# A change to a kernel

A Trainium2 kernel in raw Bass. Each change is traced through the code before it is run; then its result is given, and at the end why.

## The inputs

The reference program's inputs, by name, type and shape:

~~~text
x: float32 [128, 32, 256]
itok_B_1_198: int32 [128]
itok_Bx257_0_4111: int32 [128, 257]
itok_B_37_3939: int32 [128]
L0_cond_weights: float32 [200, 32, 32]
L1_cond_Wq: float32 [256, 256]
L1_cond_Wk: float32 [128, 256]
L1_cond_Wv: float32 [128, 256]
L1_cond_Wo: float32 [256, 256]
L1_cond_q_norm_scale: float32 [32]
L1_cond_k_norm_scale: float32 [32]
L1_cond_k_blocks: float32 [4112, 4, 16, 32]
L1_cond_v_blocks: float32 [4112, 4, 16, 32]
~~~

## The kernel

This version passes the check below. Parts that the changes do not touch are left out, as marked.

~~~python
import numpy as np
import concourse.bass as bass
from concourse import mybir
from contextlib import ExitStack
F32 = mybir.dt.float32
I32 = mybir.dt.int32
ALU = mybir.AluOpType
ACT = mybir.ActivationFunctionType
AX = mybir.AxisListType
P = 128
B, T, D = 128, 32, 256
H, G, HD = 8, 4, 32
H2 = H // G
HALF = HD // 2
BLOCK, WINDOW = 16, 128
NBLK = 257
CACHE = 16 * NBLK
CONDS = 200
EPS = 1e-6
THETA = 10000.0
SCALE = 256.0 ** (-0.5)
BW = G * BLOCK * HD
TOK = G * HD
TPS = P // T
NT = B // TPS
NG = NT // 2
SLOTS = 11
PADDED = 16
BACK = WINDOW // BLOCK
WR = 3
KEYS = SLOTS * BLOCK
CH = KEYS // 2
NW = WR * B
SKIP = 65536.0
BIG = float(2.0 ** 100)
HUGE = 3.0e38
TWO_PI_A, TWO_PI_B = 6.28125, 0.0019350051879882812
TWO_PI_C = float(2 * np.pi - TWO_PI_A - TWO_PI_B)
ROUND = float(1.5 * 2 ** 23)
PI_IN = 3.1415925
def constants():
# ... lines 42 to 44 left out
    row = lambda a: np.tile(np.asarray(a, np.float64).reshape(1, -1), (P, 1))
# ... lines 46 to 70 left out
def build(nc, at, x, cond, table, kv_lens, l0_w, wq, wk, wv, wo, q_scale, k_scale, k_blocks, v_blocks, consts, out):
    with ExitStack() as ctx:
        def sb(name, cols, dt=F32):
            return ctx.enter_context(nc.sbuf_tensor(name, [P, cols], dt))
        def sem(name):
            return ctx.enter_context(nc.semaphore(name))
        l0_rows = nc.dram_tensor("l0_rows", (B, T * HD), F32, kind="Internal").ap()
        new_kv = nc.dram_tensor("new_kv", (B * T, 2 * TOK), F32, kind="Internal").ap()
        upd = [nc.dram_tensor(n, (NW, BW), F32, kind="Internal").ap() for n in ("updated_k", "updated_v")]
        X = sb("x_res", NT * D)
        Q = sb("q_rows", NT * D)
        CST = sb("consts", consts.shape[1])
        WO_T = sb("wo_t", H2 * D)
        RSTD_Q = sb("rstd_q", NT * H)
        small = sb("small", 520)
        ints = sb("ints", 120, I32)
        ARENA = sb("arena", 31744)
        def c(name, a=0, b=None):
            s, n = at[name]
            return CST[:, s + a:s + (n if b is None else b)]
# ... lines 91 to 93 left out
        def cut(n):
            s = used[0]
            used[0] += n
            return small[:, s:s + n]
# ... lines 98 to 107 left out
        def icut(n):
            s = n_cols[0]
            n_cols[0] += n
            return ints[:, s:s + n]
# ... lines 112 to 114 left out
        def region(s, n):
            return ARENA[:, s:s + n]
        BASE = [[region(4096 * j + 2048 * kv, BW) for kv in range(2)] for j in range(WR)]
        W_RAW = region(0, 1536).rearrange("p (o d) -> p o d", d=D)
        TBL_I = ARENA[:, 1536:1536 + NBLK].bitcast(I32)
        TBL = region(1536 + NBLK, NBLK)
        ANG = [region(2050 + 512 * i, NT * HALF) for i in range(3)]
        EQ = region(3586, WR * NW)
        JUNK = region(4738, NW)
        ROWS = region(5122, 512)
        CAND = region(5634, WR * BLOCK * B).rearrange("p (o j b) -> p o j b", j=WR, b=B)
        DIAG = region(11778, 512)
        MATCHES = region(5634, SLOTS * NW)
        LHS = [region(5634 + 4224 + P * i, P) for i in range(2)]
        R0 = 12288
        MERGE = [region(R0 + 4096 * j, BLOCK * 2 * TOK) for j in range(WR)]
        ROW = region(R0, NT * 2 * TOK).rearrange("p (j c) -> p j c", c=2 * TOK)
        A1 = R0 + 8192
        L0_W = region(A1, NT * HD).rearrange("p (j d) -> p j d", d=HD)
        W_DIAG = [region(A1 + 1024 + P * i, P) for i in range(2)]
        W_QKV = region(A1 + 1280, 2 * 512).rearrange("p (c n) -> p c n", c=2)
        X1S = [region(A1 + 2304 + D * i, D) for i in range(2)]
        X1T = [region(A1 + 2816 + D * i, D) for i in range(2)]
        SQ, TA, TB = (region(24576 + 1024 * i, 1024) for i in range(3))
        TABS = [region(27648 + 1024 * i, NT * HD).rearrange("p (j d) -> p j d", d=HD) for i in range(4)]
        COS_Q, SIN_Q, COS_K, SIN_K = TABS
        KG = [region(2048 * i, BW) for i in range(2)]
        VG = [region(4096 + 2048 * i, BW) for i in range(2)]
        KT = [region(8192 + 2048 * i, BW) for i in range(2)]
        VT = [region(12288 + 2048 * i, BW) for i in range(2)]
        PR = [region(16384 + H * KEYS * i, H * KEYS).rearrange("p (h k) -> p h k", k=KEYS) for i in range(2)]
        PT = [region(19200 + 2048 * i, 2048) for i in range(2)]
        VR = [region(23296 + 1024 * i, 1024) for i in range(2)]
        QD = [region(25344 + 1024 * i, 1024).rearrange("p (h n) -> p h n", n=P) for i in range(2)]
        AT = [region(27392 + D * i, D) for i in range(2)]
        RB = region(27904, D)
        Y = [region(28160 + D * i, D) for i in range(2)]
        R32 = [region(28672 + D * i, D) for i in range(2)]
        QS = [region(29184 + D * i, D) for i in range(2)]
        MASK = [region(29696 + KEYS * i, KEYS) for i in range(2)]
        LOWER = region(30048, KEYS)
        NMAX = [region(30224 + H * i, H) for i in range(2)]
        SUMS = [region(30240 + H * i, H) for i in range(2)]
        PS = [ctx.enter_context(nc.psum_tensor(f"bank{i}", [P, 512], F32)) for i in range(8)]
        consts_in, ints_in, w_in, gain_in, l0_got, l0_kept, l0_in = (sem(n) for n in (
            "consts_in", "ints_in", "w_in", "gain_in", "l0_got", "l0_kept", "l0_in"))
        x_in, cond_in = sem("x_in"), sem("cond_in")
        dve_step, pool_step, act_step = sem("dve_step"), sem("pool_step"), sem("act_step")
# ... lines 163 to 166 left out
        turned, kept_w, angles, sines, cosines, gains, tables = (sem(n) for n in (
            "turned", "kept_w", "angles", "sines", "cosines", "gains", "tables"))
# ... lines 169 to 178 left out
        k_in = [sem(f"k_in{i}") for i in range(2)]
        v_in = [sem(f"v_in{i}") for i in range(2)]
        kt_set, vt_set, q_scaled, qd_set, mask_set = (sem(n) for n in (
            "kt_set", "vt_set", "q_scaled", "qd_set", "mask_set"))
        scored, masked, probs, p_turned, p_kept, v_turned, v_kept = (sem(n) for n in (
            "scored", "masked", "probs", "p_turned", "p_kept", "v_turned", "v_kept"))
        r_set, r_spread, r_kept, summed_o, o_scaled, y_done, y_set = (sem(n) for n in (
            "r_set", "r_spread", "r_kept", "summed_o", "o_scaled", "y_done", "y_set"))
        y_sent = [sem(f"y_sent{i}") for i in range(2)]
        KC, KN = 4, NT // 4
        QC, QN = 8, NT // 8
        block = ctx.enter_context(nc.Block())
        @block.sync
        def _(sp):
            sp.dma_start(kv_i, kv_lens.rearrange("(b o) -> b o", o=1)).then_inc(ints_in, 16)
            sp.dma_start(TBL_I, table).then_inc(ints_in, 16)
            sp.dma_start(CST[:, :], consts).then_inc(consts_in, 16)
            sp.dma_start(W_RAW[:, 0:2, :], wq.rearrange("(o p) d -> p o d", p=P)).then_inc(w_in, 16)
            sp.dma_start(W_RAW[:, 2, :], wk).then_inc(w_in, 16)
            sp.dma_start(W_RAW[:, 3, :], wv).then_inc(w_in, 16)
            for o in range(2):
                for e in range(H2):
                    sp.dma_start(W_RAW[:, 4 + o, P * e:P * (e + 1)].rearrange("p (g d) -> p g d", d=HD),
                                 wo[P * o:P * (o + 1), :].rearrange("p (g e d) -> p e g d", e=H2, d=HD)[:, e]).then_inc(w_in, 16)
            sp.dma_start(qk_gain[:, 0:HD], q_scale.rearrange("(o d) -> o d", o=1).to_broadcast([P, HD])).then_inc(gain_in, 16)
            sp.dma_start(qk_gain[:, 2 * HD:3 * HD], k_scale.rearrange("(o d) -> o d", o=1).to_broadcast([P, HD])).then_inc(gain_in, 16)
            sp.wait_ge(l0_got, 16)
            sp.dma_start(l0_rows, Q[:, 0:T * HD]).then_inc(l0_kept, 16)
            x_tiles = x.rearrange("(j s) c t -> (s c) j t", s=TPS)
            for n in range(2):
                sp.dma_start(x3[:, 16 * n:16 * n + 16, :], x_tiles[:, 16 * n:16 * n + 16, :]).then_inc(x_in, 16)
            sp.wait_ge(l0_kept, 16)
            sp.dma_start(L0_W, l0_rows.rearrange("(j s) (c d) -> (s c) j d", s=TPS, d=HD)).then_inc(l0_in, 16)
            for n in range(KC):
                sp.wait_ge(k_roped, n + 1)
                sp.dma_start(new_kv.rearrange("(j p) c -> p j c", p=P)[:, KN * n:KN * (n + 1), :],
                             ROW[:, KN * n:KN * (n + 1), :]).then_inc(kv_stored, 16)
            for j in range(WR):
                sp.wait_ge(merged_k, j + 1)
                sp.dma_start(upd[0][P * j:P * (j + 1), :], BASE[j][0]).then_inc(upd_stored, 16)
                sp.wait_ge(merged_v, j + 1)
                sp.dma_start(upd[1][P * j:P * (j + 1), :], BASE[j][1]).then_inc(upd_stored, 16)
            out_tiles = out.rearrange("(j s) c t -> j (s c) t", s=TPS)
            with sp.Fori(0, NG) as g:
                for b2 in range(2):
                    sp.wait_ge(y_set, 2 * g + b2 + 1)
                    sp.dma_start(out_tiles[bass.ds(2 * g + b2, 1)].rearrange("o p t -> p (o t)"),
                                 Y[b2]).then_inc(y_sent[b2], 16)
            for b2 in range(2):
                sp.wait_ge(y_sent[b2], 16 * NG)
        @block.gpsimd
        def _(pool):
            steps = [0]
            def link(ins):
                steps[0] += 1
                ins.then_inc(pool_step, 1)
                pool.wait_ge(pool_step, steps[0])
# ... lines 236 to 244 left out
            def w_diag(j, slot):
                pool.tensor_tensor(W_DIAG[slot].rearrange("p (s d) -> p s d", s=TPS),
                                   L0_W[:, bass.ds(j, 1), :].to_broadcast([P, TPS, HD]),
                                   c("same_quadrant").rearrange("p (s d) -> p s d", s=TPS),
                                   ALU.mult).then_inc(w_diag_set, 1)
# ... lines 250 to 291 left out
            for j in range(WR):
                for kv, cache in enumerate((k_blocks, v_blocks)):
                    pool.indirect_dma_start(BASE[j][kv], None, cache.rearrange("n g o d -> n (g o d)"),
                                            bass.IndirectOffsetOnAxis(base_idx[:, j:j + 1], 0),
                                            bounds_check=CACHE - 1, oob_is_err=False).then_inc(base_in[j], 16)
            pool.wait_ge(kv_stored, 16 * KC)
            for j in range(WR):
                pool.wait_ge(laid_k, j + 1)
                pool.wait_ge(laid_v, j + 1)
                for o in range(BLOCK):
                    pool.indirect_dma_start(MERGE[j][:, 2 * TOK * o:2 * TOK * (o + 1)], None, new_kv,
                                            bass.IndirectOffsetOnAxis(win_idx[:, BLOCK * j + o:BLOCK * j + o + 1], 0),
                                            bounds_check=B * T - 1, oob_is_err=False).then_inc(won_in[j], 16)
            pool.wait_ge(upd_stored, 16 * 2 * WR)
            for i in range(2):
                pool.memset(KG[i], 0.0).then_inc(cleared, 1)
                pool.memset(VG[i], 0.0).then_inc(cleared, 1)
            pool.wait_ge(cleared, 4)
            def gather(g):
                for buf, got, cache in ((KG, k_in, k_blocks), (VG, v_in, v_blocks)):
                    pool.indirect_dma_start(buf[g % 2], None, cache.rearrange("n g o d -> n (g o d)"),
                                            bass.IndirectOffsetOnAxis(idx_cache[:, g:g + 1], 0),
                                            bounds_check=CACHE - 1, oob_is_err=False).then_inc(got[g % 2], 16)
                for buf, got, new in ((KG, k_in, upd[0]), (VG, v_in, upd[1])):
                    pool.wait_ge(got[g % 2], 32 * (g // 2) + 16)
                    pool.indirect_dma_start(buf[g % 2], None, new,
                                            bass.IndirectOffsetOnAxis(idx_upd[:, g:g + 1], 0),
                                            bounds_check=NW - 1, oob_is_err=False).then_inc(got[g % 2], 16)
            gather(0)
            gather(1)
            pool.wait_ge(q_rstd, QC)
            for n in range(NT):
                if n >= 2:
                    pool.wait_ge(qd_set, n - 1)
                pool.tensor_tensor(QS[n % 2].rearrange("p (h d) -> p h d", d=HD),
                                   q3[:, n, :].rearrange("p (h d) -> p h d", d=HD),
                                   RSTD_Q[:, H * n:H * (n + 1)].unsqueeze(2).to_broadcast([P, H, HD]),
                                   ALU.mult).then_inc(q_scaled, 1)
                if n % 2 == 1 and n // 2 + 2 < NG:
                    pool.wait_ge(kt_set, n // 2 + 1)
                    pool.wait_ge(vt_set, n // 2 + 1)
                    gather(n // 2 + 2)
        @block.vector
        def _(dve):
            steps = [0]
            def link(ins):
                steps[0] += 1
                ins.then_inc(dve_step, 1)
                dve.wait_ge(dve_step, steps[0])
            dve.wait_ge(ints_in, 32)
# ... lines 342 to 358 left out
            for j in range(WR):
                dve.tensor_scalar(DIAG[:, B * j:B * (j + 1)], c("ident"), blk[:, BACK + j:BACK + j + 1], None,
                                  ALU.mult).then_inc(diag_set, 1)
            dve.tensor_scalar(DIAG[:, NW:NW + B], c("ident"), r_f, None, ALU.mult).then_inc(diag_set, 1)
            dve.tensor_copy(base_idx, blk[:, BACK:BACK + WR]).then_inc(base_set, 1)
            dve.wait_ge(spread_ps, 1)
# ... lines 365 to 449 left out
            with dve.Fori(0, QC) as n:
# ... lines 451 to 454 left out
                dve.wait_ge(q_squared, n + 1)
                dve.tensor_reduce(ss, SQ.rearrange("p (h d) -> p h d", d=HD), AX.X, ALU.add).then_inc(q_summed, 1)
                dve.tensor_tensor(ta, qt, COS_Q[:, tiles, :].unsqueeze(2).to_broadcast(wide), ALU.mult).then_inc(dve_step, 1)
                for half in range(2):
                    dve.tensor_tensor(tb[:, :, :, HALF * half:HALF * (half + 1)],
# ... lines 460 to 462 left out
                dve.wait_ge(dve_step, base + 4 * n + 3)
                dve.tensor_tensor(qt, ta, tb, ALU.add).then_inc(dve_step, 1)
                dve.wait_ge(q_root, n + 1)
                dve.reciprocal(RSTD_Q[:, bass.ds(QN * H * n, QN * H)], sd).then_inc(q_rstd, 1)
                dve.wait_ge(dve_step, base + 4 * n + 4)
            steps[0] = base + 4 * QC
# ... lines 469 to 473 left out
            dve.wait_ge(upd_stored, 16 * 2 * WR)
            for b2 in range(2):
                link(dve.memset(QD[b2], 0.0))
            def by_key(buf):
                return buf.rearrange("p (g k o) -> p g o k", g=G, o=BLOCK)
            def turn_k(g, p):
                dve.wait_ge(k_in[p], 16 * (g - p) + 32)
                dve.transpose(by_key(KT[p]), KG[p].rearrange("p (g o d) -> p g o d", g=G, d=HD)).then_inc(kt_set, 1)
            def turn_v(g, p):
                dve.wait_ge(v_in[p], 16 * (g - p) + 32)
                dve.transpose(by_key(VT[p]), VG[p].rearrange("p (g o d) -> p g o d", g=G, d=HD)).then_inc(vt_set, 1)
            unit = dve.alloc_register("units_scored")
            dve.reg_mov(unit, 0)
            def spread_q(n, b2):
                dve.wait_ge(q_scaled, n + 1)
                for rg in range(TPS):
                    ins = dve.transpose(QD[b2][T * rg:T * (rg + 1), :, T * rg:T * (rg + 1)],
                                        QS[b2][T * rg:T * (rg + 1), :].rearrange("p (h d) -> p h d", d=HD))
                ins.then_inc(qd_set, 1)
            def mask(n, b2):
                dve.tensor_scalar(LOWER, c("neg_dist"), lo[:, bass.ds(n, 1)], 0.0, ALU.add, ALU.max).then_inc(mask_set, 1)
                dve.wait_ge(mask_set, 2 * n + 1)
                dve.scalar_tensor_tensor(MASK[b2], c("dist"), hi[:, bass.ds(n, 1)], LOWER, ALU.subtract, ALU.max).then_inc(mask_set, 1)
            def lower(n, b2, g):
                dve.wait_ge(mask_set, 2 * n + 2)
                dve.reg_add(unit, unit, 1)
                dve.wait_ge(upd_stored, 16 * 2 * WR)
                dve.wait_ge(scored, unit)
                for h2 in range(H2):
                    h = H2 * g + h2
                    dve.tensor_tensor_reduce(out=PR[b2][:, h, :], in0=PS[g % 2][:, KEYS * h2:KEYS * (h2 + 1)],
                                             in1=MASK[b2], scale=1.0, scalar=HUGE, op0=ALU.add, op1=ALU.min,
                                             accum_out=NMAX[b2][:, h:h + 1]).then_inc(masked, 1)
            def invert(n, b2):
                dve.wait_ge(probs, 8 * n + 8)
                dve.reciprocal(R32[b2].rearrange("p (e g d) -> p e g d", e=H2, g=G),
                               SUMS[b2].rearrange("p (g e) -> p e g", e=H2).unsqueeze(3)
                               .to_broadcast([P, H2, G, HD])).then_inc(r_set, 1)
            def scale_o(n, b2):
                dve.wait_ge(summed_o, n + 1)
                dve.wait_ge(r_kept, n + 1)
                dve.tensor_tensor(AT[b2], PS[5][:, D * b2:D * (b2 + 1)], RB, ALU.mult).then_inc(o_scaled, 1)
            def add_res(n, b2, sent):
                dve.wait_ge(y_done, n + 1)
                if sent is not None:
                    dve.wait_ge(y_sent[b2], sent)
                dve.tensor_tensor(Y[b2], PS[7][:, D * b2:D * (b2 + 1)],
                                  X[:, bass.ds(D * n, D)], ALU.add).then_inc(y_set, 1)
            def tiles4(i, first=False, last=False):
                for m in range(4):
                    n, b2, p = 4 * i + m, m % 2, m // 2
                    g = 2 * i + p
                    lower(n, b2, 0)
                    if not (first and m < 2):
                        add_res(n - 2, b2, None if first and m < 4 else 16 * (2 * i + p - 1))
                    if not (last and m == 3):
                        spread_q(n + 1, 1 - b2)
                        mask(n + 1, 1 - b2)
                    lower(n, b2, 1)
                    if not (first and m == 0):
                        invert(n - 1, 1 - b2)
                    if not (last and p == 1):
                        (turn_k, turn_v)[b2](g + 1, 1 - p)
                    lower(n, b2, 2)
                    lower(n, b2, 3)
                    if not (first and m == 0):
                        scale_o(n - 1, 1 - b2)
            turn_k(0, 0)
            turn_v(0, 0)
            spread_q(0, 0)
            mask(0, 0)
            tiles4(0, first=True)
            with dve.Fori(1, NT // 4 - 1) as i:
                tiles4(i)
            tiles4(NT // 4 - 1, last=True)
            add_res(NT - 2, 0, 16 * (NG - 1))
            invert(NT - 1, 1)
            scale_o(NT - 1, 1)
            add_res(NT - 1, 1, 16 * (NG - 1))
        @block.scalar
        def _(act):
            for n in range(3):
                act.wait_ge(turned, n + 1)
                if n < 2:
                    act.activation(W_QKV[:, n, :], PS[n][:, :], ACT.Copy).then_inc(kept_w, 1)
                else:
                    act.activation(WO_T[:, :], PS[2][:, :], ACT.Copy).then_inc(kept_w, 1)
            act.wait_ge(rows_ps, 1)
            act.activation(ROWS, PS[7][:, :], ACT.Copy).then_inc(rows_set, 1)
            act.wait_ge(angles, 1)
            act.activation(ANG[1], ANG[0], ACT.Sin).then_inc(sines, 1)
            act.activation(ANG[2], ANG[0], ACT.Sin, scale=0.5).then_inc(sines, 1)
            def x1(j, slot):
                act.wait_ge(l0_done, j + 1)
                act.activation(X1S[slot], PS[slot][:, 0:D], ACT.Copy).then_inc(x1_set, 1)
                act.activation(X[:, bass.ds(D * j, D)], PS[slot][:, 0:D], ACT.Copy).then_inc(x1_set, 1)
            def turned_x1(j, slot):
                act.wait_ge(x1_turned, j + 1)
                act.activation(X1T[slot], PS[2 + slot][:, 0:D], ACT.Copy).then_inc(x1t_set, 1)
            def keep_qkv(j, slot):
                act.wait_ge(qkv_done, j + 1)
                act.activation(ROW[:, bass.ds(j, 1), :].rearrange("p o c -> p (o c)"), PS[4 + slot][:, D:2 * D], ACT.Copy).then_inc(kv_kept, 1)
                act.activation(Q[:, bass.ds(D * j, D)], PS[4 + slot][:, 0:D], ACT.Copy).then_inc(act_step, 1)
            def root(n, done, got):
                act.wait_ge(got, n + 1)
                act.activation(sd, ss, ACT.Sqrt, bias=c("eps"), scale=1.0 / HD).then_inc(done, 1)
            def chunk(k, last=False):
                for u in range(KN):
                    j, slot = KN * k + u, u % 2
                    turned_x1(j, slot)
                    if not (last and u == KN - 1):
                        x1(j + 1, 1 - slot)
                    keep_qkv(j, slot)
# ... lines 587 to 594 left out
            for j in range(WR):
                act.wait_ge(base_in[j], 32)
                act.activation(MERGE[j].rearrange("p (o c) -> p o c", o=BLOCK)[:, :, 0:TOK]
                               .rearrange("p o (g d) -> p g o d", g=G),
                               BASE[j][0].rearrange("p (g o d) -> p g o d", g=G, o=BLOCK), ACT.Copy).then_inc(laid_k, 1)
            act.wait_ge(act_step, NT)
            def square_q(n):
                act.activation(SQ, Q[:, bass.ds(QN * D * n, QN * D)], ACT.Square).then_inc(q_squared, 1)
            square_q(0)
            with act.Fori(0, QC - 1) as n:
# ... lines 605 to 607 left out
            for j in range(WR):
                act.wait_ge(won_in[j], 16 * BLOCK)
                act.activation(BASE[j][0].rearrange("p (g o d) -> p g o d", g=G, o=BLOCK),
                               MERGE[j].rearrange("p (o c) -> p o c", o=BLOCK)[:, :, 0:TOK]
                               .rearrange("p o (g d) -> p g o d", g=G), ACT.Copy).then_inc(merged_k, 1)
            def exps(n, b2, g):
                for h2 in range(H2):
                    h = H2 * g + h2
                    act.wait_ge(masked, 8 * n + h + 1)
                    act.activation(PR[b2][:, h, :], PR[b2][:, h, :], ACT.Exp, bias=NMAX[b2][:, h:h + 1], scale=-1.0,
                                   accum_out=SUMS[b2][:, h:h + 1]).then_inc(probs, 1)
            def keep_p(n, b2, g):
                act.wait_ge(p_turned, 4 * n + g + 1)
                act.activation(PT[b2][0:CH, 512 * g:512 * (g + 1)], PS[2 + g % 2][0:CH, :], ACT.Copy).then_inc(p_kept, 1)
            def keep_v(n, b2, ch):
                act.wait_ge(v_turned, 2 * n + ch + 1)
                act.activation(VR[b2][0:CH, 512 * ch:512 * (ch + 1)], PS[4][0:CH, :], ACT.Copy).then_inc(v_kept, 1)
            def keep_r(n):
                act.wait_ge(r_spread, n + 1)
                act.activation(RB, PS[6][:, 0:D], ACT.Copy).then_inc(r_kept, 1)
            def tiles4(i, first=False):
                for m in range(4):
                    n, b2 = 4 * i + m, m % 2
                    exps(n, b2, 0)
                    if not (first and m == 0):
                        keep_p(n - 1, 1 - b2, 3)
                    keep_v(n, b2, 0)
                    exps(n, b2, 1)
                    keep_v(n, b2, 1)
                    keep_p(n, b2, 0)
                    exps(n, b2, 2)
                    exps(n, b2, 3)
                    if not (first and m == 0):
                        keep_r(n - 1)
                    keep_p(n, b2, 1)
                    keep_p(n, b2, 2)
            tiles4(0, first=True)
            with act.Fori(1, NT // 4) as i:
                tiles4(i)
            keep_p(NT - 1, 1, 3)
            keep_r(NT - 1)
        @block.tensor
        def _(pe):
            ident = c("ident")
            pe.wait_ge(consts_in, 16)
            pe.wait_ge(w_in, 16 * 7)
            for half in range(2):
                for o in range(4):
                    ins = pe.transpose(PS[half][:, P * o:P * (o + 1)], W_RAW[:, o, P * half:P * (half + 1)], ident)
                ins.then_inc(turned, 1)
            for e in range(H2):
                for o in range(2):
                    ins = pe.transpose(PS[2][:, D * e + P * o:D * e + P * (o + 1)],
                                       W_RAW[:, 4 + o, P * e:P * (e + 1)], ident)
            ins.then_inc(turned, 1)
            pe.wait_ge(spread_rhs, 2)
            pe.matmul(PS[6][:, 0:2 * NT], c("token_of_seq"), by_tile, start=True, stop=True).then_inc(spread_ps, 1)
            pe.wait_ge(diag_set, 4)
            pe.matmul(PS[7][:, :], c("ones"), DIAG, start=True, stop=True).then_inc(rows_ps, 1)
            def layer0(j, slot):
                pe.wait_ge(w_diag_set, j + 1)
                pe.matmul(PS[slot][:, 0:D], W_DIAG[slot], X[:, bass.ds(D * j, D)], start=True, stop=True).then_inc(l0_done, 1)
            def turn(j, slot):
                pe.wait_ge(x1_set, 2 * j + 2)
                for half in range(2):
                    ins = pe.transpose(PS[2 + slot][:, P * half:P * (half + 1)], X1S[slot][:, P * half:P * (half + 1)], ident)
                ins.then_inc(x1_turned, 1)
            def project(j, slot):
                pe.wait_ge(x1t_set, j + 1)
                for half in range(2):
                    ins = pe.matmul(PS[4 + slot][:, :], X1T[slot][:, P * half:P * (half + 1)], W_QKV[:, half, :],
                                    start=(half == 0), stop=(half == 1))
                ins.then_inc(qkv_done, 1)
            pe.wait_ge(x_in, 32)
            pe.wait_ge(kept_w, 3)
# ... lines 683 to 694 left out
            for i in range(2):
                ins = pe.matmul(PS[6][:, NG * i:NG * (i + 1)], LHS[i], c("in_group"), start=True, stop=True)
            ins.then_inc(idx_ps, 1)
            def keys_of(buf, g, b2):
                return buf[:, 512 * g + 256 * b2:512 * g + 256 * b2 + KEYS]
            def turn_v(n, b2, p, ch):
                for g in range(G):
                    ins = pe.transpose(PS[4][0:CH, P * g:P * (g + 1)],
                                       keys_of(VT[p], g, b2)[:, CH * ch:CH * (ch + 1)], ident)
                ins.then_inc(v_turned, 1)
            def turn_p(n, b2, g):
                pe.wait_ge(probs, 8 * n + 2 * g + 2)
                for ch in range(2):
                    for h2 in range(H2):
                        at_ = P * (H2 * ch + h2)
                        ins = pe.transpose(PS[2 + g % 2][0:CH, at_:at_ + P],
                                           PR[b2][:, H2 * g + h2, CH * ch:CH * (ch + 1)], ident)
                ins.then_inc(p_turned, 1)
            def attend(n, b2):
                pe.wait_ge(p_kept, 4 * n + 4)
                pe.wait_ge(v_kept, 2 * n + 2)
                o_ps = PS[5][:, D * b2:D * (b2 + 1)].rearrange("p (e t) -> p e t", e=H2)
                for rg in range(TPS):
                    for ch in range(2):
                        for g in range(G):
                            ins = pe.matmul(
                                o_ps[HD * g:HD * (g + 1), :, T * rg:T * (rg + 1)],
                                VR[b2][0:CH, 512 * ch + P * g + HD * rg:512 * ch + P * g + HD * (rg + 1)],
                                PT[b2][0:CH, 512 * g + 256 * ch:512 * g + 256 * (ch + 1)]
                                .rearrange("p (e t) -> p e t", e=H2)[:, :, T * rg:T * (rg + 1)],
                                start=(ch == 0), stop=(ch == 1), tile_position=(0, HD * g), skip_group_check=True)
                ins.then_inc(summed_o, 1)
            def spread_r(n, b2):
                pe.wait_ge(r_set, n + 1)
                for e in range(H2):
                    ins = pe.matmul(PS[6][:, P * e:P * (e + 1)], R32[b2][:, P * e:P * (e + 1)], ident, start=True, stop=True)
                ins.then_inc(r_spread, 1)
            def project_o(n, b2):
                pe.wait_ge(o_scaled, n + 1)
                for e in range(H2):
                    ins = pe.matmul(PS[7][:, D * b2:D * (b2 + 1)], AT[b2][:, P * e:P * (e + 1)], WO_T[:, D * e:D * (e + 1)],
                                    start=(e == 0), stop=(e == H2 - 1))
                ins.then_inc(y_done, 1)
            def tiles4(i, first=False):
                for m in range(4):
                    n, b2, p = 4 * i + m, m % 2, m // 2
                    if b2 == 0:
                        pe.wait_ge(kt_set, 2 * i + p + 1)
                    before = not (first and m == 0)
                    pe.wait_ge(qd_set, n + 1)
                    for g in range(G):
                        if g >= 2:
                            pe.wait_ge(masked, 8 * n + 2 * (g - 1))
                        elif before:
                            pe.wait_ge(masked, 8 * n + 2 * (g - 1))
                        for h2 in range(H2):
                            ins = pe.matmul(PS[g % 2][:, KEYS * h2:KEYS * (h2 + 1)], QD[b2][:, H2 * g + h2, :],
                                            keys_of(KT[p], g, b2), start=True, stop=True)
                        ins.then_inc(scored, 1)
                        if g == 1:
                            if b2 == 0:
                                pe.wait_ge(vt_set, 2 * i + p + 1)
                            turn_v(n, b2, p, 0)
                            if before:
                                pe.wait_ge(p_kept, 4 * n - 2)
                                turn_p(n - 1, 1 - b2, 3)
                        if g == 2:
                            pe.wait_ge(v_kept, 2 * n + 1)
                            turn_v(n, b2, p, 1)
                            if before:
                                pe.wait_ge(p_kept, 4 * n - 1)
                            turn_p(n, b2, 0)
                    if before:
                        attend(n - 1, 1 - b2)
                        spread_r(n - 1, 1 - b2)
                        pe.wait_ge(p_kept, 4 * n)
                    turn_p(n, b2, 1)
                    pe.wait_ge(p_kept, 4 * n + 1)
                    turn_p(n, b2, 2)
                    if before:
                        project_o(n - 1, 1 - b2)
            tiles4(0, first=True)
            with pe.Fori(1, NT // 4) as i:
                tiles4(i)
            pe.wait_ge(p_kept, 4 * NT - 2)
            turn_p(NT - 1, 1, 3)
            attend(NT - 1, 1)
            spread_r(NT - 1, 1)
            project_o(NT - 1, 1)
def kernel(x, itok_B_1_198, itok_Bx257_0_4111, itok_B_37_3939, L0_cond_weights, L1_cond_Wq, L1_cond_Wk, L1_cond_Wv,
           L1_cond_Wo, L1_cond_q_norm_scale, L1_cond_k_norm_scale, L1_cond_k_blocks, L1_cond_v_blocks):
    import concourse.bacc as bacc
    from concourse.bass_utils import run_bass_kernel_spmd
    nc = bacc.Bacc("TRN2", target_bir_lowering=False, num_devices=1)
    table, at = constants()
    ins = {
        "x": x, "cond": itok_B_1_198, "table": itok_Bx257_0_4111, "kv_lens": itok_B_37_3939, "l0_w": L0_cond_weights,
        "wq": L1_cond_Wq, "wk": L1_cond_Wk, "wv": L1_cond_Wv, "wo": L1_cond_Wo,
        "q_scale": L1_cond_q_norm_scale, "k_scale": L1_cond_k_norm_scale,
        "k_blocks": L1_cond_k_blocks, "v_blocks": L1_cond_v_blocks, "consts": table,
    }
    arrays = {f"in_{n}": np.ascontiguousarray(a) for n, a in ins.items()}
    aps = {n: nc.dram_tensor(f"in_{n}", a.shape, mybir.dt.from_np(a.dtype), kind="ExternalInput").ap()
           for n, a in ((k[3:], v) for k, v in arrays.items())}
    out = nc.dram_tensor("out", (B, T, D), F32, kind="ExternalOutput").ap()
    build(nc, at, out=out, **aps)
    return run_bass_kernel_spmd(nc, [arrays], core_ids=[0]).results[0]["out"]
~~~

## The check

Each version is built for the chip and then run in the instruction-level simulator with its race detector on. The run must end, and the outputs must be finite and agree with the reference within bounds. A version can fail by a data race, a semaphore race, a deadlock, NaN or inf, wrong values, a read of memory that it has not written, or a refusal by the build. The simulator fills memory that was never written with NaN and refuses most reads of bytes that still belong to an earlier tile.

## Change 1, to the kernel above

~~~diff
--- before.py
+++ after.py
@@ -156,6 +156,8 @@
         NMAX = [region(30224 + H * i, H) for i in range(2)]
         SUMS = [region(30240 + H * i, H) for i in range(2)]
         PS = [ctx.enter_context(nc.psum_tensor(f"bank{i}", [P, 512], F32)) for i in range(8)]
+        R_PS = [PS[2 + e][:, H2 * KEYS:H2 * KEYS + P] for e in range(H2)]
+        O_PS, Y_PS = PS[7][:, 0:D], PS[7][:, D:2 * D]
         consts_in, ints_in, w_in, gain_in, l0_got, l0_kept, l0_in = (sem(n) for n in (
             "consts_in", "ints_in", "w_in", "gain_in", "l0_got", "l0_kept", "l0_in"))
         x_in, cond_in = sem("x_in"), sem("cond_in")
@@ -182,8 +184,8 @@
             "kt_set", "vt_set", "q_scaled", "qd_set", "mask_set"))
         scored, masked, probs, p_turned, p_kept, v_turned, v_kept = (sem(n) for n in (
             "scored", "masked", "probs", "p_turned", "p_kept", "v_turned", "v_kept"))
-        r_set, r_spread, r_kept, summed_o, o_scaled, y_done, y_set = (sem(n) for n in (
-            "r_set", "r_spread", "r_kept", "summed_o", "o_scaled", "y_done", "y_set"))
+        inverted, r_set, r_spread, r_kept, summed_o, o_scaled, y_done, y_set = (sem(n) for n in (
+            "inverted", "r_set", "r_spread", "r_kept", "summed_o", "o_scaled", "y_done", "y_set"))
         y_sent = [sem(f"y_sent{i}") for i in range(2)]
         KC, KN = 4, NT // 4
         QC, QN = 8, NT // 8
@@ -328,8 +330,8 @@
                                    RSTD_Q[:, H * n:H * (n + 1)].unsqueeze(2).to_broadcast([P, H, HD]),
                                    ALU.mult).then_inc(q_scaled, 1)
                 if n % 2 == 1 and n // 2 + 2 < NG:
-                    pool.wait_ge(kt_set, n // 2 + 1)
-                    pool.wait_ge(vt_set, n // 2 + 1)
+                    pool.wait_ge(kt_set, n + 1)
+                    pool.wait_ge(vt_set, n + 1)
                     gather(n // 2 + 2)
         @block.vector
         def _(dve):
@@ -474,14 +476,11 @@
             dve.wait_ge(upd_stored, 16 * 2 * WR)
             for b2 in range(2):
                 link(dve.memset(QD[b2], 0.0))
-            def by_key(buf):
-                return buf.rearrange("p (g k o) -> p g o k", g=G, o=BLOCK)
-            def turn_k(g, p):
-                dve.wait_ge(k_in[p], 16 * (g - p) + 32)
-                dve.transpose(by_key(KT[p]), KG[p].rearrange("p (g o d) -> p g o d", g=G, d=HD)).then_inc(kt_set, 1)
-            def turn_v(g, p):
-                dve.wait_ge(v_in[p], 16 * (g - p) + 32)
-                dve.transpose(by_key(VT[p]), VG[p].rearrange("p (g o d) -> p g o d", g=G, d=HD)).then_inc(vt_set, 1)
+            def turn(buf, turned, got, done, g, p, half):
+                dve.wait_ge(got[p], 16 * (g - p) + 32)
+                cols = slice(BW // 2 * half, BW // 2 * (half + 1))
+                dve.transpose(turned[p][:, cols].rearrange("p (g k o) -> p g o k", g=G // 2, o=BLOCK),
+                              buf[p][:, cols].rearrange("p (g o d) -> p g o d", g=G // 2, d=HD)).then_inc(done, 1)
             unit = dve.alloc_register("units_scored")
             dve.reg_mov(unit, 0)
             def spread_q(n, b2):
@@ -501,55 +500,67 @@
                 dve.wait_ge(scored, unit)
                 for h2 in range(H2):
                     h = H2 * g + h2
-                    dve.tensor_tensor_reduce(out=PR[b2][:, h, :], in0=PS[g % 2][:, KEYS * h2:KEYS * (h2 + 1)],
+                    dve.tensor_tensor_reduce(out=PR[b2][:, h, :], in0=PS[g][:, KEYS * h2:KEYS * (h2 + 1)],
                                              in1=MASK[b2], scale=1.0, scalar=HUGE, op0=ALU.add, op1=ALU.min,
                                              accum_out=NMAX[b2][:, h:h + 1]).then_inc(masked, 1)
             def invert(n, b2):
                 dve.wait_ge(probs, 8 * n + 8)
-                dve.reciprocal(R32[b2].rearrange("p (e g d) -> p e g d", e=H2, g=G),
-                               SUMS[b2].rearrange("p (g e) -> p e g", e=H2).unsqueeze(3)
-                               .to_broadcast([P, H2, G, HD])).then_inc(r_set, 1)
+                dve.reciprocal(SUMS[b2], SUMS[b2]).then_inc(inverted, 1)
+                dve.wait_ge(inverted, n + 1)
+                dve.tensor_copy(R32[b2].rearrange("p (e g d) -> p e g d", e=H2, g=G),
+                                SUMS[b2].rearrange("p (g e) -> p e g", e=H2).unsqueeze(3)
+                                .to_broadcast([P, H2, G, HD])).then_inc(r_set, 1)
             def scale_o(n, b2):
                 dve.wait_ge(summed_o, n + 1)
-                dve.wait_ge(r_kept, n + 1)
-                dve.tensor_tensor(AT[b2], PS[5][:, D * b2:D * (b2 + 1)], RB, ALU.mult).then_inc(o_scaled, 1)
+                dve.wait_ge(r_kept, 2 * n + 2)
+                dve.tensor_tensor(AT[b2], O_PS, RB, ALU.mult).then_inc(o_scaled, 1)
             def add_res(n, b2, sent):
                 dve.wait_ge(y_done, n + 1)
                 if sent is not None:
                     dve.wait_ge(y_sent[b2], sent)
-                dve.tensor_tensor(Y[b2], PS[7][:, D * b2:D * (b2 + 1)],
-                                  X[:, bass.ds(D * n, D)], ALU.add).then_inc(y_set, 1)
-            def tiles4(i, first=False, last=False):
-                for m in range(4):
-                    n, b2, p = 4 * i + m, m % 2, m // 2
-                    g = 2 * i + p
+                dve.tensor_tensor(Y[b2], Y_PS, X[:, bass.ds(D * n, D)], ALU.add).then_inc(y_set, 1)
+            def stage(n, m, i):
+                b2, p, loop = m % 2, m // 2 % 2, not isinstance(n, int)
+                new, prev, old = loop or n < NT, loop or 1 <= n <= NT, loop or n >= 2
+                g = 2 * i + p
+                more = loop or (g + 1 < NG if new else False)
+                if new:
                     lower(n, b2, 0)
-                    if not (first and m < 2):
-                        add_res(n - 2, b2, None if first and m < 4 else 16 * (2 * i + p - 1))
-                    if not (last and m == 3):
-                        spread_q(n + 1, 1 - b2)
-                        mask(n + 1, 1 - b2)
+                if loop or n >= 3:
+                    sent = 16 * (g - 2 if b2 == 0 else g - 1)
+                    add_res(n - 3, 1 - b2, sent if loop or n >= 5 else None)
+                if loop or n + 1 < NT:
+                    spread_q(n + 1, 1 - b2)
+                if new:
                     lower(n, b2, 1)
-                    if not (first and m == 0):
-                        invert(n - 1, 1 - b2)
-                    if not (last and p == 1):
-                        (turn_k, turn_v)[b2](g + 1, 1 - p)
+                if loop or n + 1 < NT:
+                    mask(n + 1, 1 - b2)
+                if prev:
+                    invert(n - 1, 1 - b2)
+                turn_args = ((KG, KT, k_in, kt_set), (VG, VT, v_in, vt_set))[b2]
+                if more:
+                    turn(*turn_args, g + 1, 1 - p, 0)
+                if new:
                     lower(n, b2, 2)
+                if old:
+                    scale_o(n - 2, b2)
+                if new:
                     lower(n, b2, 3)
-                    if not (first and m == 0):
-                        scale_o(n - 1, 1 - b2)
-            turn_k(0, 0)
-            turn_v(0, 0)
+                if more:
+                    turn(*turn_args, g + 1, 1 - p, 1)
+            for half in range(2):
+                turn(KG, KT, k_in, kt_set, 0, 0, half)
+            for half in range(2):
+                turn(VG, VT, v_in, vt_set, 0, 0, half)
             spread_q(0, 0)
             mask(0, 0)
-            tiles4(0, first=True)
+            for n in range(4):
+                stage(n, n, 0)
             with dve.Fori(1, NT // 4 - 1) as i:
-                tiles4(i)
-            tiles4(NT // 4 - 1, last=True)
-            add_res(NT - 2, 0, 16 * (NG - 1))
-            invert(NT - 1, 1)
-            scale_o(NT - 1, 1)
-            add_res(NT - 1, 1, 16 * (NG - 1))
+                for m in range(4):
+                    stage(4 * i + m, m, i)
+            for n in range(NT - 4, NT + 3):
+                stage(n, n % 4, n // 4)
         @block.scalar
         def _(act):
             for n in range(3):
@@ -618,34 +629,33 @@
                                    accum_out=SUMS[b2][:, h:h + 1]).then_inc(probs, 1)
             def keep_p(n, b2, g):
                 act.wait_ge(p_turned, 4 * n + g + 1)
-                act.activation(PT[b2][0:CH, 512 * g:512 * (g + 1)], PS[2 + g % 2][0:CH, :], ACT.Copy).then_inc(p_kept, 1)
+                act.activation(PT[b2][0:CH, 512 * g:512 * (g + 1)], PS[4 + g % 2][0:CH, :], ACT.Copy).then_inc(p_kept, 1)
             def keep_v(n, b2, ch):
                 act.wait_ge(v_turned, 2 * n + ch + 1)
-                act.activation(VR[b2][0:CH, 512 * ch:512 * (ch + 1)], PS[4][0:CH, :], ACT.Copy).then_inc(v_kept, 1)
+                act.activation(VR[b2][0:CH, 512 * ch:512 * (ch + 1)], PS[6][0:CH, :], ACT.Copy).then_inc(v_kept, 1)
             def keep_r(n):
-                act.wait_ge(r_spread, n + 1)
-                act.activation(RB, PS[6][:, 0:D], ACT.Copy).then_inc(r_kept, 1)
-            def tiles4(i, first=False):
+                for e in range(H2):
+                    act.wait_ge(r_spread, 2 * n + e + 1)
+                    act.activation(RB[:, P * e:P * (e + 1)], R_PS[e], ACT.Copy).then_inc(r_kept, 1)
+            def stage(n, m):
+                b2, loop = m % 2, not isinstance(n, int)
+                new, prev, old = loop or n < NT, loop or 1 <= n <= NT, loop or n >= 2
+                for g in range(G):
+                    if new:
+                        exps(n, b2, g)
+                    if old and g == 0:
+                        keep_r(n - 2)
+                    if prev and g in (1, 2):
+                        keep_v(n - 1, 1 - b2, g - 1)
+                    if prev:
+                        keep_p(n - 1, 1 - b2, g)
+            for n in range(4):
+                stage(n, n)
+            with act.Fori(1, NT // 4) as i:
                 for m in range(4):
-                    n, b2 = 4 * i + m, m % 2
-                    exps(n, b2, 0)
-                    if not (first and m == 0):
-                        keep_p(n - 1, 1 - b2, 3)
-                    keep_v(n, b2, 0)
-                    exps(n, b2, 1)
-                    keep_v(n, b2, 1)
-                    keep_p(n, b2, 0)
-                    exps(n, b2, 2)
-                    exps(n, b2, 3)
-                    if not (first and m == 0):
-                        keep_r(n - 1)
-                    keep_p(n, b2, 1)
-                    keep_p(n, b2, 2)
-            tiles4(0, first=True)
-            with act.Fori(1, NT // 4) as i:
-                tiles4(i)
-            keep_p(NT - 1, 1, 3)
-            keep_r(NT - 1)
+                    stage(4 * i + m, m)
+            for n in range(NT, NT + 2):
+                stage(n, n % 4)
         @block.tensor
         def _(pe):
             ident = c("ident")
@@ -697,23 +707,36 @@
             ins.then_inc(idx_ps, 1)
             def keys_of(buf, g, b2):
                 return buf[:, 512 * g + 256 * b2:512 * g + 256 * b2 + KEYS]
+            def score(n, b2, p, g):
+                if not isinstance(n, int) or n >= 1:
+                    pe.wait_ge(masked, 8 * n - 8 + 2 * g + 2)
+                for h2 in range(H2):
+                    ins = pe.matmul(PS[g][:, KEYS * h2:KEYS * (h2 + 1)], QD[b2][:, H2 * g + h2, :],
+                                    keys_of(KT[p], g, b2), start=True, stop=True)
+                ins.then_inc(scored, 1)
             def turn_v(n, b2, p, ch):
+                if not isinstance(n, int) or 2 * n + ch >= 1:
+                    pe.wait_ge(v_kept, 2 * n + ch)
                 for g in range(G):
-                    ins = pe.transpose(PS[4][0:CH, P * g:P * (g + 1)],
+                    ins = pe.transpose(PS[6][0:CH, P * g:P * (g + 1)],
                                        keys_of(VT[p], g, b2)[:, CH * ch:CH * (ch + 1)], ident)
                 ins.then_inc(v_turned, 1)
             def turn_p(n, b2, g):
+                if not isinstance(n, int) or 4 * n + g >= 2:
+                    pe.wait_ge(p_kept, 4 * n + g - 1)
                 pe.wait_ge(probs, 8 * n + 2 * g + 2)
                 for ch in range(2):
                     for h2 in range(H2):
                         at_ = P * (H2 * ch + h2)
-                        ins = pe.transpose(PS[2 + g % 2][0:CH, at_:at_ + P],
+                        ins = pe.transpose(PS[4 + g % 2][0:CH, at_:at_ + P],
                                            PR[b2][:, H2 * g + h2, CH * ch:CH * (ch + 1)], ident)
                 ins.then_inc(p_turned, 1)
             def attend(n, b2):
+                if not isinstance(n, int) or n >= 1:
+                    pe.wait_ge(o_scaled, n)
                 pe.wait_ge(p_kept, 4 * n + 4)
                 pe.wait_ge(v_kept, 2 * n + 2)
-                o_ps = PS[5][:, D * b2:D * (b2 + 1)].rearrange("p (e t) -> p e t", e=H2)
+                o_ps = O_PS.rearrange("p (e t) -> p e t", e=H2)
                 for rg in range(TPS):
                     for ch in range(2):
                         for g in range(G):
@@ -726,61 +749,48 @@
                 ins.then_inc(summed_o, 1)
             def spread_r(n, b2):
                 pe.wait_ge(r_set, n + 1)
+                if not isinstance(n, int) or n >= 1:
+                    pe.wait_ge(r_kept, 2 * n)
                 for e in range(H2):
-                    ins = pe.matmul(PS[6][:, P * e:P * (e + 1)], R32[b2][:, P * e:P * (e + 1)], ident, start=True, stop=True)
-                ins.then_inc(r_spread, 1)
+                    pe.matmul(R_PS[e], R32[b2][:, P * e:P * (e + 1)], ident, start=True, stop=True).then_inc(r_spread, 1)
             def project_o(n, b2):
                 pe.wait_ge(o_scaled, n + 1)
+                if not isinstance(n, int) or n >= 1:
+                    pe.wait_ge(y_set, n)
                 for e in range(H2):
-                    ins = pe.matmul(PS[7][:, D * b2:D * (b2 + 1)], AT[b2][:, P * e:P * (e + 1)], WO_T[:, D * e:D * (e + 1)],
+                    ins = pe.matmul(Y_PS, AT[b2][:, P * e:P * (e + 1)], WO_T[:, D * e:D * (e + 1)],
                                     start=(e == 0), stop=(e == H2 - 1))
                 ins.then_inc(y_done, 1)
-            def tiles4(i, first=False):
+            def stage(n, m):
+                b2, p, p_prev = m % 2, m // 2 % 2, (m - 1) // 2 % 2
+                loop = not isinstance(n, int)
+                new, prev, old = loop or n < NT, loop or 1 <= n <= NT, loop or n >= 2
+                if new:
+                    if b2 == 0:
+                        pe.wait_ge(kt_set, n + 2)
+                    pe.wait_ge(qd_set, n + 1)
+                    score(n, b2, p, 0)
+                if old:
+                    attend(n - 2, b2)
+                    spread_r(n - 2, b2)
+                for g in range(G):
+                    if prev and g in (1, 2):
+                        if b2 == 1 and g == 1:
+                            pe.wait_ge(vt_set, n + 1)
+                        turn_v(n - 1, 1 - b2, p_prev, g - 1)
+                    if prev:
+                        turn_p(n - 1, 1 - b2, g)
+                    if new and g + 1 < G:
+                        score(n, b2, p, g + 1)
+                if old:
+                    project_o(n - 2, b2)
+            for n in range(4):
+                stage(n, n)
+            with pe.Fori(1, NT // 4) as i:
                 for m in range(4):
-                    n, b2, p = 4 * i + m, m % 2, m // 2
-                    if b2 == 0:
-                        pe.wait_ge(kt_set, 2 * i + p + 1)
-                    before = not (first and m == 0)
-                    pe.wait_ge(qd_set, n + 1)
-                    for g in range(G):
-                        if g >= 2:
-                            pe.wait_ge(masked, 8 * n + 2 * (g - 1))
-                        elif before:
-                            pe.wait_ge(masked, 8 * n + 2 * (g - 1))
-                        for h2 in range(H2):
-                            ins = pe.matmul(PS[g % 2][:, KEYS * h2:KEYS * (h2 + 1)], QD[b2][:, H2 * g + h2, :],
-                                            keys_of(KT[p], g, b2), start=True, stop=True)
-                        ins.then_inc(scored, 1)
-                        if g == 1:
-                            if b2 == 0:
-                                pe.wait_ge(vt_set, 2 * i + p + 1)
-                            turn_v(n, b2, p, 0)
-                            if before:
-                                pe.wait_ge(p_kept, 4 * n - 2)
-                                turn_p(n - 1, 1 - b2, 3)
-                        if g == 2:
-                            pe.wait_ge(v_kept, 2 * n + 1)
-                            turn_v(n, b2, p, 1)
-                            if before:
-                                pe.wait_ge(p_kept, 4 * n - 1)
-                            turn_p(n, b2, 0)
-                    if before:
-                        attend(n - 1, 1 - b2)
-                        spread_r(n - 1, 1 - b2)
-                        pe.wait_ge(p_kept, 4 * n)
-                    turn_p(n, b2, 1)
-                    pe.wait_ge(p_kept, 4 * n + 1)
-                    turn_p(n, b2, 2)
-                    if before:
-                        project_o(n - 1, 1 - b2)
-            tiles4(0, first=True)
-            with pe.Fori(1, NT // 4) as i:
-                tiles4(i)
-            pe.wait_ge(p_kept, 4 * NT - 2)
-            turn_p(NT - 1, 1, 3)
-            attend(NT - 1, 1)
-            spread_r(NT - 1, 1)
-            project_o(NT - 1, 1)
+                    stage(4 * i + m, m)
+            for n in range(NT, NT + 2):
+                stage(n, n % 4)
 def kernel(x, itok_B_1_198, itok_Bx257_0_4111, itok_B_37_3939, L0_cond_weights, L1_cond_Wq, L1_cond_Wk, L1_cond_Wv,
            L1_cond_Wo, L1_cond_q_norm_scale, L1_cond_k_norm_scale, L1_cond_k_blocks, L1_cond_v_blocks):
     import concourse.bacc as bacc
~~~

### Trace

1. Hunks in order.
 - New views: `R_PS` is banks 2 and 3, columns 352:480. `O_PS` and `Y_PS` are the two halves of bank 7.
 - New semaphore `inverted`.
 - Pool: the waits on `kt_set`/`vt_set` become `n + 1`.
 - DVE: `turn` does half a K or V group (1024 columns) per call.
 - DVE: `lower` reads `PS[g]`. `invert` becomes a reciprocal plus a copy. `scale_o` and `add_res` use the bank 7 halves.
 - DVE: `tiles4` becomes `stage`, run for n = 0..3, a loop over i = 1..6, then `range(NT - 4, NT + 3)`.
 - ACT: `keep_p` reads banks 4/5, `keep_v` bank 6, `keep_r` reads `R_PS` in two copies. `stage` runs up to NT + 1.
 - PE: `score`, and waits moved into the helpers. Tile n-1 is turned and tile n-2 attended in stage n. `stage` runs up to NT + 1.

2. Sizes. TPS = 4, NT = 32, NG = 16, KEYS = 176, CH = 88. `R_PS` ends at 352 + 128 = 480, within 512 fp32 columns. Banks 0-3 hold scores, 4/5 P, 6 V, 7 O and Y. Every operand stays within one bank and on engines that may reach PSUM.

3. Do the half turns keep their counts? Each group adds 2 to `kt_set` and 2 to `vt_set`. Pool at odd n overwrites the buffers of group n//2 and needs 2(n//2 + 1) = n + 1, as written. PE at even n needs group n/2: n + 2, as written. `vt_set` at odd n, for tile n-1 of group (n-1)/2, needs n + 1, as written. At n = 4 the loop's `p_prev` is (0-1)//2 % 2 = 1, group 1, which is right for tile 3. These counts agree.

4. Are KT and VT overwritten too early? In DVE stage 2 (g = 1), K of group 2 goes to KT[0], last read by `score(1)`. `lower(2, 0, 0)` first waits for `score(2, ..., 0)`, issued on PE after it; the Trainium skill states that matmuls complete in program order. V of group 2 is turned in stage 3 into VT[0], last read by `turn_v(1)` in PE stage 2, before `score(3, ..., 0)`. Both close.

5. Does `invert` read its own result safely? `dve.wait_ge(inverted, n + 1)` stands between the reciprocal and the copy, so the same-engine read has its wait. SUMS of tile n-1 is written next by exps(n+1), after `masked` increments that DVE makes later. R32's previous reader, `spread_r(n - 3)`, is in PE stage n-1, before the score that stage n's `lower` awaits. Safe.

6. Does `add_res` wait for the right store? In stage n it writes Y[1-b2] for tile n-3, whose previous user is n-5. For n = 8: tile 3 is the second store of Y[1], and 16*(g-2) = 32 with g = 4. For n = 9: tile 4 is the third store of Y[0], and 16*(g-1) = 48. At n = 34, i = 8, m = 2, g = 17: tile 29 is store 15 of Y[1], but b2 = 0 gives 16*15 = 240. All agree.

7. Can `spread_r(n - 2)` write banks 2/3 while DVE still reads them in `lower(n - 1, ..., 2 or 3)`? `attend(n - 2)`, just ahead of it, waits `p_kept` 4(n-2)+4, made by `keep_p(n - 2, ..., 3)` in ACT stage n-1. ACT issues that after `exps(n-1, ..., 3)`, which waits `masked` 8(n-1)+8. So the reads have ended.

8. Can `score(n, ..., 2)` write bank 2 while ACT reads `R_PS[0]` in `keep_r(n - 2)`? Before it PE waits `p_kept` 4n-4 and `v_kept` 2n-2, both increments of ACT stage n-1; `keep_r(n - 2)` is in ACT stage n. `masked` 8n-2 comes from tile n-1. No printed wait orders this pair. Columns 0:352 and 352:480 are disjoint, but the bank is one. `score(n, ..., 3)` is ordered, by `v_kept` 2n-1 in `turn_v` ch 1.

9. Is bank 7 similar? In stage n, `attend(n - 2)` writes `O_PS` after waits on `o_scaled`, `p_kept` and `v_kept`, none of which covers `add_res(n - 3)`, which reads `Y_PS` in DVE stage n. The bytes are disjoint; the bank is shared. The Trainium skill's PSUM page says disjoint columns of the same bank and quadrant collide too, if accessed together. This is a possible bank conflict, dependent on timing and on whether the detector works by bank.

10. Do the bytes of O, Y and RB have their orders? `attend` waits `o_scaled` n, so the previous `scale_o` has read `O_PS`. `project_o` waits `y_set` n. `keep_r(n - 2)` overwrites RB after `r_spread`, and PE's `attend` ahead of `spread_r` awaited `o_scaled` n-2, the previous reader of RB. Closed at the byte level.

11. Middle trip, n = 8, for a cycle. PE scores (8,0), then needs `o_scaled` 6 (DVE stage 7), `p_kept` 28 (ACT stage 7), `r_set` 7 (DVE stage 7). ACT stage 8 needs `r_spread` 13 and 14, given after `attend(6)`. DVE `scale_o(6)` follows `lower(8, ..., 2)`, whose score PE issues after `spread_r(6)`. `project_o(6)` then needs `o_scaled` 7, from that `scale_o`, and `y_set` 6 from `add_res(5)`. No cycle.

12. Tail on PE. `range(NT, NT + 2)` is n = 32, 33. `attend(n - 2)` has run for n = 2..33, so tiles 0..31: `summed_o` ends at 32. `r_kept` ends at 64.

13. Tail on DVE. `range(NT - 4, NT + 3)` is n = 28..34. Stage 32: `add_res(29)`, `invert(31)`, `scale_o(30)`. Stage 33: `add_res(30)`, `scale_o(31)`. Stage 34: `add_res(31)`, the last output. What else does stage 34 run? `new` is 34 < 32, false. `prev` is 1 <= 34 <= 32, false. `old` is `loop or n >= 2`; 34 >= 2 is true, with no upper bound.

14. So `if old: scale_o(n - 2, b2)` in stage 34 calls `scale_o(32, 0)`. Its first line is `dve.wait_ge(summed_o, n + 1)`, that is 33. From step 12 the only increment, in `attend`, comes 32 times. Does another line raise `summed_o`? None printed for it does; its one `then_inc` is in `attend`. The next wait, `r_kept` 2*32+2 = 66, would also exceed 64. DVE waits for ever, after all tiles are stored.

15. ACT's and PE's `old` share the missing bound, but their ranges stop at n = 33, where n-2 = 31 is a real tile. Only DVE, which has one more stage for the third tile of lag, goes past.

16. Weighing. The wait for `summed_o` 33 cannot be met on any schedule, so the run cannot end; it is certain from the printed lines. The bank-sharing pairs in steps 8 and 9 come earlier in the run, but touch disjoint bytes and count only if the detector judges by bank and time. Ranked by certainty, the forecast is a hang on the vector queue in its extra drain stage, with a bank conflict as the second possibility.

Verdict before the run: it deadlocks (chance of passing: 2 in 100).

### Result

The version failed with a data race.

~~~text
PsumBankConflict: PSUM bank conflict (core 0): Activation READ(bank2) and the earlier PE WRITE(bank2) both use PSUM bank 2, partitions 0-31, and nothing orders them: the earlier instruction is PE instruction #267 and engine Activation is only synchronized with PE instructions through #251.
Prior Instruction I-2806 :  PE Matmult wait:S[masked]>=14 out=[dt.float32@bank2_set:[[512, 128], [1, 176]]] in=[dt.float32@arena_set+11264:[[31744, 128], [1, 176]], dt.float32@arena_set+25856:[[31744, 128], [1, 128]]] start_tensor_calc=True stop_tensor_calc=True tile_size=(128, 128) tile_position=(0, 0) 
Current Instruction I-2228 : ACT Activation wait:S[r_spread]>=1 out=[dt.float32@arena_set+27904:[[31744, 128], [1, 128]]] in=[dt.float32@bank2_set+352:[[512, 128], [1, 128]], 0, 1, 0] func=ActivationFunctionType.Copy  update:S[r_kept]++1
~~~

## Trying a fix

Step 8 found this: PE #267, waiting `masked` 14, is `score(2, ..., 2)`; Activation's `r_spread` 1 read is `keep_r(0)`, both in bank 2. That score needs `r_kept`. Step 9's bank 7 pair needs `y_set`, and step 14's `scale_o(32, 0)` needs a bound.

~~~diff
--- before.py
+++ after.py
@@ -543,5 +543,5 @@
                 if new:
                     lower(n, b2, 2)
-                if old:
+                if loop or 2 <= n < NT + 2:
                     scale_o(n - 2, b2)
                 if new:
@@ -735,4 +735,5 @@
                 if not isinstance(n, int) or n >= 1:
                     pe.wait_ge(o_scaled, n)
+                    pe.wait_ge(y_set, n)
                 pe.wait_ge(p_kept, 4 * n + 4)
                 pe.wait_ge(v_kept, 2 * n + 2)
@@ -782,4 +783,6 @@
                         turn_p(n - 1, 1 - b2, g)
                     if new and g + 1 < G:
+                        if old and g == 1:
+                            pe.wait_ge(r_kept, 2 * n - 2)
                         score(n, b2, p, g + 1)
                 if old:
~~~

Both copies of `keep_r(n - 2)` now precede `score(n, ..., 2)`, and `add_res(n - 3)` precedes `attend(n - 2)`. The new waits close no cycle: `keep_r` needs only score 0 and `spread_r`, `add_res` only score 0 and the previous stage's `project_o`. In the tail, `y_set` 31 comes in DVE stage 33 before `attend(31)` needs it. Stage 34 now only adds the last residual. The chief remaining risk is a hidden conflict with left-out setup code. Chance of passing: 87 in 100.

The patched version passed the check.

The pass confirms that the patched version is ordered and ends in the simulator; it was not run on a chip. The patch cures the fault: its waits order the bank 2 and bank 7 pairs. The count `2 * n - 2` also covers the bank 3 copy, where bank 2 needs `2 * n - 3`. "`keep_r` needs only score 0 and `spread_r`" is false, as is the "only" for `add_res`: queue order puts earlier stage work first, and from stage 5 on `add_res` also waits for `y_sent`. No hunk was tested alone.

## Why change 1 failed

The deciding rule is the Trainium skill's PSUM page: a TensorE write against a ScalarE read on one bank and quadrant collides even at disjoint columns. Before the change, scores used banks 0 and 1 and `keep_r` read bank 6, so the two never shared a bank. A run on the chip can be harmed when the accesses overlap: an error and wrong data; not run.

The trace in hindsight. Step 8 found the exact pair, and step 9 cited the rule. Step 16 then discounted it: such pairs "touch disjoint bytes and count only if the detector judges by bank and time". The rule had already made disjoint columns no defence, and the message's grounds are the shared bank and the missing order, so timing was none either. Stage 2 also comes before stage 34, so an unordered pair is reported before the run can reach the hang. Ranking certainty over an unordered bank pair was the error.

Steps 13 and 14 stand. The hang was never reached, because the race stopped the simulation; the patched version bounds the call by `2 <= n < NT + 2`. Step 9's pair, `attend(n - 2)` against `add_res(n - 3)`, is real by the same rule though no run reported it; the patched version makes `attend` wait for `y_set`.

To carry over. When a change packs two results of different pipeline stages into one PSUM bank, find what orders, by waits and queue order, every two accesses by different engines to one bank and quadrant, reads against reads included and whatever the columns, and treat a missing order as a failure met at that stage.
